# A change to a kernel

A Trainium2 kernel in raw Bass. Each change is traced through the code before it is run; then its result is given, and at the end why.

## The inputs

The reference program's inputs, by name, type and shape:

~~~text
x: float32 [2, 64, 64, 256]
L0_conv_Wq: float32 [256, 256]
L0_conv_Wk: float32 [256, 256]
L0_conv_Wv1: float32 [256, 256]
L0_conv_Wv2: float32 [256, 256]
L0_conv_Wo: float32 [256, 256]
L0_conv_ln_agg_g: float32 [256]
L0_conv_ln_agg_b: float32 [256]
L0_conv_W1: float32 [256, 512]
L0_conv_b1: float32 [512]
L0_conv_W2: float32 [512, 256]
L0_conv_b2: float32 [256]
L0_conv_ln_out_g: float32 [256]
L0_conv_ln_out_b: float32 [256]
L1_conv_mh_in_w: float32 [1160, 256]
L1_conv_mh_conv_w: float32 [640, 1, 4]
L1_conv_mh_conv_b: float32 [640]
L1_conv_mh_dt_bias: float32 [8]
L1_conv_mh_A_log: float32 [8]
L1_conv_mh_D: float32 [8]
L1_conv_mh_norm_w: float32 [512]
L1_conv_mh_out_w: float32 [256, 512]
L1_conv_mv_in_w: float32 [1160, 256]
L1_conv_mv_conv_w: float32 [640, 1, 4]
L1_conv_mv_conv_b: float32 [640]
L1_conv_mv_dt_bias: float32 [8]
L1_conv_mv_A_log: float32 [8]
L1_conv_mv_D: float32 [8]
L1_conv_mv_norm_w: float32 [512]
L1_conv_mv_out_w: float32 [256, 512]
L1_conv_fc_w: float32 [256, 1024]
L1_conv_fc_b: float32 [256]
~~~

## The kernel

This version passes the check below. Parts that the changes do not touch are left out, as marked.

~~~python
from contextlib import ExitStack
import concourse.bass as bass
from concourse import mybir
F32 = mybir.dt.float32
F32R = mybir.dt.float32r
ALU = mybir.AluOpType
ACT = mybir.ActivationFunctionType
AX_X = mybir.AxisListType.X
P = 128
BANK = 512
B, N, E = 2, 64, 256
H = 8
DK = E // H
PAIRS = H // 2
TOK = B * N * N
# ... lines 16 to 25 left out
NH = 8
HD = DI // NH
CT = DI // P
# ... lines 29 to 32 left out
L = 64
CHUNK = 512
TT = CHUNK // P
SEQS = CHUNK // L
NCHUNK = TOK // CHUNK
A_LOG_MAX = 80.0
def need(eng, sem, value):
    if isinstance(value, int) and value <= 0:
        return
    eng.wait_ge(sem, value)
def need_apart(eng, passed, *waits):
    for sem, value in waits:
        need(eng, sem, value)
    eng.sem_inc(passed, 1)
# ... lines 47 to 55 left out
class Chain:
    def __init__(self, eng, sem, base=0):
        self.eng, self.sem, self.base, self.n = eng, sem, base, 0
# ... lines 59 to 63 left out
    def wait(self):
        self.eng.wait_ge(self.sem, self.value())
# ... lines 66 to 82 left out
def block_attention(nc, x, W, qk_dram, v_dram, out_dram, raw, head):
# ... lines 84 to 99 left out
    with ExitStack() as ctx:
        t_ = Tools(nc, ctx, "att")
        sb, sem = t_.sb, t_.sem
        bank = t_.banks(NB)
# ... lines 104 to 113 left out
            wqk_ = {n: e_.sb(f"wqk_{n}", [P, 2, KT, E], F32R) for n in ("hi", "lo")}
# ... lines 115 to 122 left out
            wv_ = {n: e_.sb(f"wv_{n}", [P, KT, 2 * E], F32R) for n in ("hi", "lo")}
            xT = {n: [e_.sb(f"xT{u}_{n}", [P, KT, CHUNK], F32R) for u in range(2)] for n in ("hi", "lo")}
# ... lines 125 to 146 left out
        o_copied, o_stored = sem("o_copied"), [sem(f"o_stored{u}") for u in range(2)]
# ... lines 148 to 179 left out
        def _(sp):
# ... lines 181 to 192 left out
            def store(c, e):
# ... lines 194 to 196 left out
                for d8 in range(STRIP_D // 2 if c * N + (e + 1) * EB == NC * N else STRIP_D):
                    sp.dma_start(rows.rearrange("(x d) (i j) -> d x i j", d=STRIP_D, i=EB)[d8],
                                 ev[e % 2][d8:P:16, :, d8 * N:(d8 + 1) * N]).then_inc(o_stored[e % 2], 16)
# ... lines 200 to 227 left out
            for u in range(2):
                sp.wait_ge(o_stored[u], 16 * STRIP_D * (B * PAIRS * N // EB // 2))
            sp.wait_ge(head_loaded, 16 * HEAD)
        PIECES = [(lo, min(lo + BANK // N, DD)) for lo in range(0, DD, BANK // N)]
# ... lines 232 to 236 left out
        def wait_for_att(eng, t):
            if t == 0:
                eng.wait_ge(t_by_dve, N // JB // 2)
                eng.wait_ge(v_done, XN * TT)
            if t % STEPS == 0:
                eng.wait_ge(t_copied, att_copied(t // STEPS))
# ... lines 243 to 275 left out
        def _(dve):
# ... lines 277 to 281 left out
            def invert(n, k):
                js = slice(k * JK, (k + 1) * JK)
                dve.wait_ge(exped, n * NK + k + 1)
                if n == 0 or k >= SUMS_BY_ACT:
                    dve.tensor_reduce(rsum[:, js, :], raw[:, js, :, :], AX_X, ALU.add).then_inc(summed, 1)
# ... lines 287 to 292 left out
            def split_w(n):
                src, loaded, parts = ((wqk[:, :, :, :], qk_w_loaded, wqk_),
                                      (wv[:, :, :, :].rearrange("p k v n -> p k (v n)"), v_w_loaded, wv_))[n]
                hi, lo = (parts[h][:] for h in ("hi", "lo"))
                dve.wait_ge(loaded, 32)
                dve.tensor_copy(hi, src).then_inc(w_split, 1)
                dve.wait_ge(w_split, 2 * n + 1)
                dve.tensor_tensor(lo, src, hi, ALU.subtract).then_inc(w_split, 1)
            def xT_lo(u):
                if u < 2 * XN:
                    for k in range(KT):
                        dve.wait_ge(xT_hi_ready, 2 * u + k + 1)
                        dve.tensor_tensor(xT["lo"][u % 2][:, k, :], T_[u // XN][k], xT["hi"][u % 2][:, k, :],
                                          ALU.subtract).then_inc(xT_lo_ready, 1)
# ... lines 307 to 467 left out
        def _(act):
            act.wait_ge(w_zeroed, 2)
            act.wait_ge(kb_zeroed, 2)
            def load_q(n, piece):
                need(act, scored, n * NG)
                b, cols = piece % B, N * N // 4
                lo = piece // B * cols
                act.dma_start(q[b * 64:(b + 1) * 64, lo:lo + cols],
                              qk_dram[n * 64:(n + 1) * 64, b * N * N + lo:b * N * N + lo + cols]).then_inc(q_loaded, 16)
            def load_k_part(n, c, b):
                need(act, scored, n * NG + (c - 1) * (KL // LB))
                for h2 in range(2):
                    lo = (2 * b + h2) * DK
# ... lines 481 to 510 left out
            def copy_att(n, g):
# ... lines 512 to 515 left out
                act.activation(att[n % 2][:, :, g * JB:(g + 1) * JB],
                               X_[g % 2][:, :].rearrange("p (j m) -> p m j", j=JB), ACT.Copy).then_inc(t_copied, 1)
            def turn_v2_of_pool(c):
                act.wait_ge(v2_loaded, c * 32 + 32)
                need(act, av_by_pool, (c - 1) * (N // 2))
                act.activation(v2sb[c % 2][:, :, :], v2raw[:, DD:], ACT.Copy).then_inc(v2_in_sb, 1)
            def turn_v2(c, i):
# ... lines 523 to 528 left out
                lo, hi = PIECES[i]
                act.activation(v2d[:, lo:hi], v2raw[:, lo:hi], ACT.Copy).then_inc(v2_in_ps, 1)
            def build(c, k):
# ... lines 532 to 535 left out
                for h2 in range(2):
                    r = slice(h2 * N, (h2 + 1) * N)
                    act.activation(w[k % 2][r, :, :, h2 * 16:h2 * 16 + STRIP_D],
                                   v1[half][r, (k % 4) * WB:(k % 4 + 1) * WB, :]
                                   .rearrange("p i (s d) -> p i s d", s=STRIPS), ACT.Copy).then_inc(w_built, 1)
            def evict(c, i):
# ... lines 542 to 545 left out
                act.activation(ev[e % 2][:, i % EB, :], bank[(c * N + i) % NB][:, :], ACT.Copy).then_inc(o_copied, 1)
# ... lines 547 to 550 left out
            def xT_hi(u):
                if u < 2 * XN:
# ... lines 553 to 556 left out
                    for k in range(KT):
                        act.wait_ge(transposed, 2 * u + k + 1)
                        act.activation(xT["hi"][u % 2][:, k, :], T_[u // XN][k], ACT.Copy).then_inc(xT_hi_ready, 1)
            def evict_qk(t, m):
# ... lines 561 to 563 left out
                act.activation(qk[t % 2][:, m, :], Q_[(4 * t + m) % 6], ACT.Copy).then_inc(qk_by[0], 1)
            def evict_v(v, tile):
# ... lines 566 to 568 left out
                act.activation(vs[v % 2][:, tile, :], bank[(TT * v + tile) % NB][:, :], ACT.Copy).then_inc(v_by[0], 1)
            def load_head(i):
                if i == 0:
                    act.wait_ge(turned, PAIRS * (N // JB))
                    for u in range(2):
                        act.wait_ge(o_stored[u], ((NC - 2) * (N // EB // 2) + CHUNK // N // EB) * 16 * STRIP_D)
# ... lines 575 to 588 left out
            def store_last():
                act.wait_ge(o_copied, NC * N)
                rows = out_dram[(PAIRS - 1) * 2 * DK:, (B * N - EB) * N:].rearrange("(x d) (i j) -> d x i j", d=STRIP_D, i=EB)
                for d8 in range(STRIP_D // 2, STRIP_D):
                    act.dma_start(rows[d8], ev[1][d8:P:16, :, d8 * N:(d8 + 1) * N]).then_inc(o_stored[1], 16)
# ... lines 594 to 671 left out
        self.wf = [{v: t_.sb(f"wf{d}_{v}", [P, CT, E], F32R) for v in ("hi", "lo")} for d in range(2)]
        self.xT_hi, self.xT_lo = (t_.sb(f"xT_{v}", [P, KT, CHUNK], F32R) for v in ("hi", "lo"))
# ... lines 674 to 676 left out
def block_mlp(nc, x, attn_dram, x1, mamba, carried, head):
    with ExitStack() as ctx:
        t_ = Tools(nc, ctx, "mlp")
        sb, sem = t_.sb, t_.sem
        bank = t_.banks()
        WO_, HID_, OUT_ = bank[0:2], bank[2:6], bank[6:8]
        ORDER = (2, 3, 0, 1)
        HN = TOK // P // 2
# ... lines 685 to 689 left out
        hT = {n: [sb(f"hT{u}_{n}", [P, KT, CHUNK], F32R) for u in range(2)] for n in ("hi", "lo")}
        w1_ = {n: sb(f"w1_{n}", [P, KT, F], F32R) for n in ("hi", "lo")}
# ... lines 692 to 716 left out
        o_stored = [sem(f"o_stored{u}") for u in range(2)]
# ... lines 718 to 731 left out
        def _(sp):
# ... lines 733 to 738 left out
            def store(c, u):
                sp.wait_ge(o_ready, c + 1)
                sp.dma_start(rows_out[c], o[u][:, :, :]).then_inc(o_stored[u], 16)
# ... lines 742 to 764 left out
            for u in range(2):
                sp.wait_ge(o_stored[u], NCHUNK // 2 * 16)
        @block.gpsimd
        def _(pool):
# ... lines 769 to 771 left out
            for k in range(KT):
                pool.tensor_copy(w1_["hi"][:, k], w1[:, k]).then_inc(w1_split, 1)
            pool.wait_ge(w1_split, KT)
            for k in range(KT):
                pool.tensor_tensor(w1_["lo"][:, k], w1[:, k], w1_["hi"][:, k], ALU.subtract).then_inc(w1_split, 1)
            def split_first_x1():
                pool.wait_ge(x1T_copied, KT)
                pool.tensor_copy(carried.xT_hi[:, :, :], x1T[:, :, :]).then_inc(x0_hi_ready, 1)
# ... lines 780 to 795 left out
            for d in range(2):
                pool.tensor_tensor(fcw[d][:, 0:KT, :], fcw[d][:, 0:KT, :], fcw[d][:, KT:, :], ALU.add).then_inc(fc_summed, 1)
        @block.tensor
        def _(pe):
# ... lines 800 to 817 left out
            def turn_x1(c):
                if c < 0:
                    return
                pe.wait_ge(o_ready, c + 1)
                pe.wait_ge(hid_ready, FT * min(c + 2, NCHUNK))
                need(pe, rows_copied, c)
                need(pe, raw_copied, 2 * c)
                for k in range(KT):
                    for t in range(TT):
                        mm = pe.transpose(HID_[k][:, t * P:(t + 1) * P], o[c % 2][:, t, k * P:(k + 1) * P], ident[:, :])
                    mm.then_inc(x1_turned, 1)
# ... lines 829 to 871 left out
            def fold(d):
                pe.wait_ge(fc_summed, d + 1)
                pe.wait_ge(*(hT_lo_ready, 2 * NCHUNK) if d == 0 else (hid_ready, FT * NCHUNK))
# ... lines 875 to 896 left out
        def _(act):
# ... lines 898 to 901 left out
            def copy_hT(c, u):
                for k in range(KT):
                    act.wait_ge(h_turned, 2 * c + k + 1)
                    act.activation(hT["hi"][u][:, k, :], WO_[k][:, :], ACT.Copy).then_inc(hT_hi_ready, 1)
            def copy_x1T(c):
# ... lines 907 to 911 left out
                for k in range(KT):
                    act.wait_ge(x1_turned, 2 * c + k + 1)
                    act.activation(x1T[:, k, :], HID_[k][:, :], ACT.Copy).then_inc(x1T_copied, 1)
            def copy_rows(c):
# ... lines 916 to 919 left out
                act.activation(raw_rows[:, :], HID_[0][:, 0:P], ACT.Copy).then_inc(rows_copied, 1)
            def copy_raw(c):
# ... lines 922 to 924 left out
                for d in range(2):
                    act.activation(raw[d][:, c * TT:(c + 1) * TT, :],
                                   HID_[1][:, 0:P].rearrange("p (t h) -> p t h", t=TT)[:, :, d * NH:(d + 1) * NH],
                                   ACT.Copy).then_inc(raw_copied, 1)
# ... lines 929 to 941 left out
            for c in range(NCHUNK):
# ... lines 943 to 951 left out
                if c == 11:
                    act.wait_ge(x_ready, 1)
                    act.activation(step_["e"][:, 0:HN, :], step_["e"][:, 0:HN, :], ACT.Exp, scale=-1.0).then_inc(e_ready, 1)
                if c == 13:
                    act.wait_ge(u_ready, 1)
                    act.activation(step_["lnu"][:, 0:HN, :], step_["u"][:, 0:HN, :], ACT.Ln).then_inc(ln_ready, 1)
# ... lines 958 to 960 left out
            for c in (NCHUNK - 2, NCHUNK - 1):
# ... lines 962 to 964 left out
                if c == NCHUNK - 2:
                    act.wait_ge(fold_w_loaded, 16 * 6)
                    for d in range(2):
                        act.wait_ge(folded, d + 1)
                        for m in range(CT):
                            act.activation(carried.wf[d]["hi"][:, m, :], FOLD_[d][m // 2][:, (m % 2) * E:(m % 2 + 1) * E],
                                           ACT.Copy, scale=normw[d][:, m:m + 1]).then_inc(wf_hi_ready, 1)
# ... lines 972 to 974 left out
        def _(dve):
            def wide(v):
                return v[:, :].unsqueeze(1).broadcast_to((P, TT, E))
            def layer_norm(n, c, chain, v, out, gain, bias, done):
# ... lines 979 to 993 left out
                dve.tensor_tensor(out[:, :, :], out[:, :, :], wide(bias), ALU.add).then_inc(done, 1)
            def front(c, u):
# ... lines 996 to 998 left out
                for half in range(2):
                    dve.wait_ge(wo_done, 2 * c + half + 1)
                    s = slice(2 * half, 2 * half + 2)
                    dve.tensor_tensor(h[u][:, s, :], WO_[half][:, :].rearrange("p (t e) -> p t e", t=2),
                                      xin[u][:, s, :], ALU.add).then_inc(added, 1)
# ... lines 1004 to 1010 left out
                        dve.tensor_tensor(hT["lo"][u][:, k, :], WO_[k][:, :], hT["hi"][u][:, k, :], ALU.subtract)\
                            .then_inc(hT_lo_ready, 1)
            def back(c, u):
                chain = Chain(dve, b_chain, c * LINKS[1])
                dve.tensor_tensor(hb[u][:, :, :], h[u][:, :, :], wide(row["b2"]), ALU.add).then_inc(b2_added, 1)
                dve.wait_ge(b2_added, c + 1)
                for half in range(2):
                    dve.wait_ge(w2_done, 2 * c + half + 1)
                    s = slice(2 * half, 2 * half + 2)
                    dve.tensor_tensor(hb[u][:, s, :], OUT_[half][:, :].rearrange("p (t e) -> p t e", t=2),
                                      hb[u][:, s, :], ALU.add).then_inc(w2_added, 1)
# ... lines 1022 to 1027 left out
            def softplus(c):
# ... lines 1029 to 1037 left out
                if c == 10:
                    dve.wait_ge(raw_copied, NCHUNK)
                    dve.tensor_tensor(s["x"], raw[0][:, 0:HN, :], per_head(dtb[0], HN), ALU.add).then_inc(dt_chain, 1)
# ... lines 1041 to 1043 left out
                if c == 12:
                    dve.wait_ge(e_ready, 1)
                    dve.tensor_scalar(s["u"], s["e"], 1.0, None, ALU.add).then_inc(dt_chain, 1)
                    dve.wait_ge(dt_chain, 2)
                    dve.scalar_tensor_tensor(out=s["d"], in0=s["u"], scalar=-1.0, in1=s["e"],
                                             op0=ALU.add, op1=ALU.subtract).then_inc(u_ready, 1)
                if c == 14:
# ... lines 1051 to 1054 left out
                    dve.tensor_tensor(s["lnu"], s["lnu"], s["d"], ALU.subtract).then_inc(dt_chain, 1)
                    dve.wait_ge(dt_chain, 4)
                    dve.scalar_tensor_tensor(out=dt[0][:, 0:HN, :], in0=s["x"], scalar=0.0, in1=s["lnu"],
                                             op0=ALU.max, op1=ALU.add).then_inc(dt_chain, 1)
                    dve.wait_ge(dt_chain, 5)
                    dve.wait_ge(nega_chain, 6)
                    dve.tensor_tensor(s["u"], dt[0][:, 0:HN, :], per_head(nega[0], HN), ALU.mult).then_inc(prod_ready, 1)
            front(0, 0)
            low_of_hT(0, 0)
            for c in range(NCHUNK):
                if c + 1 < NCHUNK:
                    front(c + 1, 1 - c % 2)
                back(c, c % 2)
                softplus(c)
            dve.wait_ge(fold_w_loaded, 16 * 6)
            for d in range(2):
                dve.wait_ge(wf_hi_ready, CT * d + CT)
                for m in range(CT):
                    dve.scalar_tensor_tensor(out=carried.wf[d]["lo"][:, m, :],
                                             in0=FOLD_[d][m // 2][:, (m % 2) * E:(m % 2 + 1) * E],
                                             scalar=normw[d][:, m:m + 1], in1=carried.wf[d]["hi"][:, m, :],
                                             op0=ALU.mult, op1=ALU.subtract)
def block_mamba(nc, W2, x1, out, prev, carried, dt_dram):
    with ExitStack() as ctx:
        t_ = Tools(nc, ctx, "mb")
        sb, sem = t_.sb, t_.sem
        bank = t_.banks()
        PR_ = bank[0:3]
        G_ = bank[3]
        YA_, YB_ = bank[4:6], bank[6:8]
        O_ = bank[4:8]
        PAIR = SEQS // 2
        NT = TOK // P
# ... lines 1088 to 1093 stand in the diff
        ones = sb("ones", [P, 1])
        neghalf = sb("neghalf", [P, TT])
        win_hi, win_lo = carried.win_hi, carried.win_lo
        raw, dtt, step_of_dt, dtb, nega = carried.raw, carried.dt, carried.step, carried.dtb, carried.nega
        wf, xT_hi, xT_lo = carried.wf, carried.xT_hi, carried.xT_lo
        cw, cb = [[sb(f"{n}{d}", shape) for d in range(2)] for n, shape in (("cw", [P, GR, TAPS]), ("cb", [P, GR]))]
        dhead = [sb(f"dhead{d}", [P, NH]) for d in range(2)]
        dskip = [sb(f"dskip{d}", [P, NH, L]) for d in range(2)]
        bias = sb("bias", [P, E])
        xin = [sb(f"xin{u}", [P, TT, E]) for u in range(2)]
        ot = [sb(f"ot{u}", [P, TT, E]) for u in range(2)]
# ... lines 1105 to 1108 left out
        xtok = sb("xtok", [P, PAIR, DI])
        dAb = sb("dAb", [P, PAIR, NH * L])
        inj = sb("inj", [P, PAIR, NH, L])
        S = sb("S", [P, PAIR, NH * L])
        y_ = {n: sb(f"y_{n}", [P, CT, CHUNK], F32R) for n in ("hi", "lo")}
# ... lines 1114 to 1128 left out
        o_stored = [sem(f"o_stored{u}") for u in range(2)]
        turned, xT_copied, x_split, proj_done = sem("turned"), sem("xT_copied"), sem("x_split"), sem("proj_done")
        seeded, tapped, conv_done = sem("seeded"), sem("tapped"), sem("conv_done")
        bc_silued, x_silued, z_silued = sem("bc_silued"), sem("x_silued"), sem("z_silued")
        xtok_done, xtok_copied, g_done = sem("xtok_done"), sem("xtok_copied"), sem("g_done")
        inj_ready, scanned, s_ready = sem("inj_ready"), sem("scanned"), sem("s_ready")
        skip_set, skip_added = sem("skip_set"), sem("skip_added")
        y_done, y_read, squared = sem("y_done"), sem("y_read"), sem("squared")
        y_hi_ready, y_lo_ready = [sem(f"y_hi_ready{n}") for n in range(2)], sem("y_lo_ready")
        sq_halved, sq_added, col_done, col_read, rstd_ready = (sem("sq_halved"), sem("sq_added"), sem("col_done"),
# ... lines 1139 to 1146 stand in the diff
        NG = len(GROUPS)
        XORDER = [g[1] for g in GROUPS if g[0] == "x"]
        X_GROUP = [i for i, g in enumerate(GROUPS) if g[0] == "x"]
        Z_GROUP = [i for i, g in enumerate(GROUPS) if g[0] == "z"]
        XTOK_BANK = (1, 2, 0, 1)
        def way(c):
            return c // NCHUNK
        def io_value(c):
# ... lines 1155 to 1160 stand in the diff
        grid = {n: a.rearrange("(b h c t q) e -> b q h c t e", b=B, h=N, t=2, q=2)
                for n, a in (("x", x1), ("o", out), ("p", prev), ("d", dt_dram[2]))}
        block = ctx.enter_context(nc.Block())
        @block.sync
        def _(sp):
            def move(name, c, tile, to_dram, done):
                if way(c) == 0:
# ... lines 1168 to 1170 left out
                for b in range(B):
                    for q in range(2):
                        a = tile[q * L:(q + 1) * L, 2 * b:2 * b + 2, :]
                        d = grid[name][b, q, :, c - NCHUNK]
                        sp.dma_start(*((d, a) if to_dram else (a, d))).then_inc(done, 16)
            def load_x1(c):
                if c < ALL:
                    need(sp, turned, 2 * (c - 2))
                    move("x", c, xin[c % 2], False, in_loaded[c % 2])
            def load_prev(c):
                if NCHUNK <= c < ALL:
                    if c == NCHUNK:
                        for u in range(2):
                            sp.wait_ge(o_stored[u], NCHUNK // 2 * 16)
                    sp.wait_ge(o_stored[c % 2], io_value(c - 2))
                    move("p", c, ot[c % 2], False, pv_loaded[c % 2])
            def load_decay(c):
                if c < ALL:
                    need(sp, scanned, PAIR * c)
                    for q in range(2):
                        src = dt_dram[way(c)].rearrange("(g q n) -> g q n", g=4, q=2)[c % NCHUNK // 4, q]
                        n = PAIR * NH * L
                        sp.dma_start(dAb[q * L:(q + 1) * L, :, :].rearrange("p a n -> p (a n)"),
                                     src[(c % 4) * n:(c % 4 + 1) * n].partition_broadcast(L))\
# ... lines 1195 to 1204 left out
            store_decay(0, 0, HN)
            for d, w in enumerate(W2):
                sp.dma_start(dhead[d][:, :], w["D"].partition_broadcast(P)).then_inc(skip_loaded, 16)
            sp.dma_start(bias[:, :], W2[0]["fc_b"].partition_broadcast(P)).then_inc(skip_loaded, 16)
            sp.wait_ge(dA_stored, 16)
            load_decay(0)
            load_x1(2)
# ... lines 1212 to 1218 stand in the diff
                load_x1(k + 3)
                load_decay(k + 2)
                for n, (d, n0, n1, at) in enumerate(PARTS):
                    if k == at["store"]:
# ... lines 1223 to 1225 left out
                if k == 2:
                    sp.wait_ge(raw_stored, 16)
                    for b in range(B):
                        for q in range(2):
# ... lines 1230 to 1235 stand in the diff
        def _(pool):
            make_identity(pool, ident, const_set)
            pool.memset(ones[:, :], 1.0).then_inc(const_set, 1)
            pool.memset(neghalf[:, :], -0.5).then_inc(const_set, 1)
            pool.wait_ge(const_set, NCONST - 2)
            for q in range(2):
                r = slice(q * L, (q + 1) * L)
                pool.tensor_copy(diag[r, :], ident[r, r]).then_inc(const_set, 1)
            pool.wait_ge(const_set, NCONST)
            def inject(c):
                if c in (NCHUNK // 2, NCHUNK):
                    pool.wait_ge(dt_ready, c // (NCHUNK // 2))
                for p in range(PAIR):
                    pool.tensor_tensor(inj[:, p], diag[:, :].unsqueeze(1).broadcast_to((P, NH, L)),
                                       dtt[way(c)][:, c % NCHUNK * PAIR + p, :].unsqueeze(2).broadcast_to((P, NH, L)), ALU.mult)\
                        .then_inc(inj_ready, 1)
            def root(c):
                pool.wait_ge(col_read, c + 1)
                need(pool, out_read, TT * c)
                pool.tensor_tensor(rstd[:, :], ms[:, :], neghalf[:, :], ALU.pow).then_inc(rstd_ready, 1)
            def y_hi(c):
                need(pool, out_done, TT * c)
                pool.wait_ge(y_read, 4 * c + 2)
                pool.tensor_copy(y_["hi"][:, 0:2, :], y[:, 0:2, :]).then_inc(y_hi_ready[0], 1)
            def y_lo(c, half):
                pool.wait_ge(y_hi_ready[half], c + 1)
                s = slice(2 * half, 2 * half + 2)
                pool.tensor_tensor(y_["lo"][:, s, :], y[:, s, :], y_["hi"][:, s, :], ALU.subtract).then_inc(y_lo_ready, 1)
            def add_skip(c, *pairs):
                for p in pairs:
                    pool.wait_ge(s_ready, PAIR * c + p + 1)
                    pool.tensor_tensor(S[:, p, :], S[:, p, :], dskip[way(c)][:, :, :].rearrange("p h t -> p (h t)"), ALU.add)\
                        .then_inc(skip_added, 1)
            inject(0)
            pool.wait_ge(skip_loaded, 16 * 3)
            for d in range(2):
                pool.tensor_tensor(dskip[d][:, :, :], diag[:, :].unsqueeze(1).broadcast_to((P, NH, L)),
                                   dhead[d][:, :].unsqueeze(2).broadcast_to((P, NH, L)), ALU.mult).then_inc(skip_set, 1)
            pool.wait_ge(scanned, PAIR)
            inject(1)
            pool.wait_ge(skip_set, 2)
# ... lines 1277 to 1292 stand in the diff
            def turn_first_decay():
                pe.wait_ge(first_zeroed, 2)
                for g in range(HN // 16):
                    mm = pe.transpose(G_[:, g * P:(g + 1) * P], step_of_dt["u"][:, g * 16:(g + 1) * 16, :]
                                      .rearrange("p n h -> p (n h)"), ident[:, :])
                mm.then_inc(first_turned, 1)
            def turn_decay(n, b):
                _, n0, n1, _ = PARTS[n]
                pe.wait_ge(dA_zeroed, 2 * n + 2)
                for g in range((n1 - n0) // 16):
                    mm = pe.transpose(b[:, g * P:(g + 1) * P], step_of_dt["u"][:, n0 + g * 16:n0 + (g + 1) * 16, :]
                                      .rearrange("p n h -> p (n h)"), ident[:, :])
                mm.then_inc(dA_turned, 1)
# ... lines 1306 to 1313 stand in the diff
            def group(c, i):
                kind, m, col, b = GROUPS[i]
                if i == 0:
                    need(pe, x_split, 2 * c)
                if kind == "z":
                    if m > 0:
                        pe.wait_ge(z_silued, CT * c + m)
                elif 0 < m < CT:
                    pe.wait_ge(conv_done, GR * c + m)
                xT_, win_ = {"hi": xT_hi, "lo": xT_lo}, {"hi": win_hi[way(c)], "lo": win_lo[way(c)]}
                for n, (k, x, w) in enumerate([(k, xn, wn) for k in range(KT) for xn, wn in SPLIT]):
                    mm = pe.matmul(PR_[b][:, :], win_[w][:, k, col:col + P], xT_[x][:, k, :],
                                   start=(n == 0), stop=(n == 3 * KT - 1))
                mm.then_inc(proj_done, 1)
            def turn_x(c):
                pe.wait_ge(x_silued, CT * c + CT)
                for p in range(PAIR):
                    if p == 0:
                        pe.wait_ge(conv_done, GR * c + 4)
                    elif p == 1:
                        pe.wait_ge(z_silued, CT * c + CT)
                        for n, (_, _, _, at) in enumerate(PARTS):
                            if c == at["store"] + 1:
# ... lines 1337 to 1339 left out
                    else:
                        pe.wait_ge(xtok_copied, PAIR * c + 1)
                    for m in range(CT):
                        mm = pe.transpose(PR_[XTOK_BANK[p]][:, m * P:(m + 1) * P], xc[:, m, p * P:(p + 1) * P],
                                          ident[:, :])
                    mm.then_inc(xtok_done, 1)
            def products_of_b_c(c):
                pe.wait_ge(bc_silued, 2 * c + 2)
                need(pe, s_ready, PAIR * c)
                for s in range(SEQS):
                    mm = pe.matmul(G_[(s % 2) * L:(s % 2 + 1) * L, (s // 2) * L:(s // 2 + 1) * L],
                                   bc[:, 0, s * L:(s + 1) * L], bc[:, 1, s * L:(s + 1) * L], start=True, stop=True)
                mm.then_inc(g_done, 1)
            def y_products(c):
                pe.wait_ge(skip_added, PAIR * c + PAIR)
                pe.wait_ge(xtok_copied, PAIR * c + PAIR)
                for half in range(2):
                    if half == 1:
                        need(pe, y_read, 4 * c)
                    for q in range(2):
                        if c > 0:
                            pe.wait_ge(out_read, TT * (c - 1) + 2 * half + q + 1)
                        r = slice(q * L, (q + 1) * L)
                        for hp in range(2):
                            for p in range(PAIR):
                                for h2 in range(2):
                                    h = 4 * half + 2 * hp + h2
                                    col = (hp * PAIR + p) * L
                                    mm = pe.matmul((YA_, YB_)[half][q][h2 * HD:(h2 + 1) * HD, col:col + L],
                                                   xtok[r, p, h * HD:(h + 1) * HD], S[r, p, h * L:(h + 1) * L],
                                                   start=True, stop=True)
                        mm.then_inc(y_done, 1)
            def project_hi(c, half):
                pe.wait_ge(y_hi_ready[half], c + 1)
                for t in range(TT):
                    if half == 0 and t % 2 == 0:
                        pe.wait_ge(y_read, 4 * c + t + 2)
                    for m in (2 * half, 2 * half + 1):
                        for wn in ("hi", "lo"):
                            pe.matmul(O_[t][:, 0:E], y_["hi"][:, m, t * P:(t + 1) * P], wf[way(c)][wn][:, m, :],
                                      start=(m == 0 and wn == "hi"), stop=False)
            def project_lo(c):
                pe.wait_ge(y_lo_ready, 2 * c + 2)
                for t in range(TT):
                    for m in range(CT):
                        mm = pe.matmul(O_[t][:, 0:E], y_["lo"][:, m, t * P:(t + 1) * P], wf[way(c)]["hi"][:, m, :],
                                       start=False, stop=(m == CT - 1))
                    mm.then_inc(out_done, 1)
            def columns(c):
                pe.wait_ge(sq_added, c + 1)
                for t in range(TT):
                    mm = pe.matmul(O_[-1][:, E + t:E + t + 1], sq[:, 0, t * P:(t + 1) * P], ones[:, :], start=True, stop=True)
                mm.then_inc(col_done, 1)
            group(0, 0)
            pe.wait_ge(const_set, NCONST)
# ... lines 1395 to 1400 stand in the diff
                        group(k + 1, i)
                        if i == 4 and k > 0:
                            project_lo(k - 1)
                            columns(k - 1)
                if k == ALL - 1:
# ... lines 1406 to 1409 left out
                for n, (_, _, _, at) in enumerate(PARTS):
                    if k == at["store"]:
                        pe.wait_ge(z_silued, CT * (k + 2))
                        turn_decay(n, PR_[2])
                if k + 1 < ALL:
                    turn_x(k + 1)
# ... lines 1416 to 1422 stand in the diff
                    project_hi(k, 1)
            project_lo(ALL - 1)
            columns(ALL - 1)
        @block.scalar
        def _(act):
            def copy_x1(c):
# ... lines 1429 to 1435 stand in the diff
                act.activation(cv[:, m, :], PR_[j % 2][:, :], ACT.Copy, scale=cw[way(c)][:, m, TAPS - 1:TAPS])\
                    .then_inc(seeded, 1)
            def silu_z(c, m):
                need(act, sq_halved, c - 1)
                act.wait_ge(proj_done, NG * c + Z_GROUP[m] + 1)
                act.activation(zs[c % 2][:, m, :], PR_[2][:, :], ACT.Silu).then_inc(z_silued, 1)
            def silu_bc(c):
                act.wait_ge(conv_done, GR * c + 1)
                need(act, g_done, c)
                for n in range(2):
                    r = slice(n * DS, (n + 1) * DS)
                    act.activation(bc[:, n, :], cv[r, CT, :], ACT.Silu, bias=cb[way(c)][r, CT:CT + 1]).then_inc(bc_silued, 1)
            def silu_x(c, m):
                need(act, xtok_done, PAIR * c)
                act.wait_ge(conv_done, GR * c + m + 2)
                act.activation(xc[:, m, :], cv[:, m, :], ACT.Silu, bias=cb[way(c)][:, m:m + 1]).then_inc(x_silued, 1)
            def copy_xtok(c):
                need(act, y_done, 4 * c)
                for p in range(PAIR):
                    act.wait_ge(xtok_done, PAIR * c + p + 1)
                    act.activation(xtok[:, p, :], PR_[XTOK_BANK[p]][:, :], ACT.Copy).then_inc(xtok_copied, 1)
            def y_hi(c):
                need(act, out_done, TT * c)
                act.wait_ge(y_read, 4 * c + 4)
                act.activation(y_["hi"][:, 2:4, :], y[:, 2:4, :], ACT.Copy).then_inc(y_hi_ready[1], 1)
            def square(c, half):
                act.wait_ge(y_read, 4 * c + 2 * half + 2)
                s = slice(2 * half, 2 * half + 2)
                act.activation(zs[c % 2][:, s, :], y[:, s, :], ACT.Square).then_inc(squared, 1)
            def exp_negative(n):
                _, n0, n1, _ = PARTS[n]
# ... lines 1467 to 1469 left out
            def log_and_inverse(n):
                _, n0, n1, _ = PARTS[n]
                act.wait_ge(u_ready, n + 1)
                act.activation(step_of_dt["lnu"][:, n0:n1, :], step_of_dt["u"][:, n0:n1, :], ACT.Ln).then_inc(ln_ready, 1)
                act.wait_ge(ln_ready, n + 1)
                act.activation(step_of_dt["r"][:, n0:n1, :], step_of_dt["lnu"][:, n0:n1, :], ACT.Exp, scale=-1.0)\
                    .then_inc(r_ready, 1)
            def decay_of(n):
                _, n0, n1, _ = PARTS[n]
                act.wait_ge(prod_ready, n + 1)
                act.activation(step_of_dt["u"][:, n0:n1, :], step_of_dt["u"][:, n0:n1, :], ACT.Exp).then_inc(dA_ready, 1)
            def copy_dAT(n, b):
                _, n0, n1, _ = PARTS[n]
# ... lines 1483 to 1485 left out
                act.activation(dAT[:, 0:g, :], b[:, 0:g * P].rearrange("p (g n) -> p g n", g=g), ACT.Copy)\
                    .then_inc(dAT_ready, 1)
            act.wait_ge(first_turned, 1)
            act.activation(dAT[:, 0:2, :], G_[:, 0:2 * P].rearrange("p (g n) -> p g n", g=2), ACT.Copy)\
                .then_inc(first_ready, 1)
            act.wait_ge(w_loaded, 16 * 4)
            for k in range(-1, ALL):
                c = k + 1
                if c < ALL:
# ... lines 1495 to 1500 left out
                    silu_x(c, 0)
                    seed(c, 3)
                    silu_x(c, 1)
                    silu_z(c, 2)
# ... lines 1505 to 1521 stand in the diff
                        exp_negative(n)
                    if k == at["log"]:
# ... lines 1524 to 1529 stand in the diff
                for q in range(2):
                    dve.memset(step_of_dt["u"][q * L:q * L + 1, 0:HN, :], 0.0).then_inc(first_zeroed, 1)
            def parts_of(n):
                d, n0, n1, _ = PARTS[n]
                return d, n1 - n0, {name: t[:, n0:n1, :] for name, t in step_of_dt.items()}, slice(n0, n1)
            def add_bias(n):
# ... lines 1536 to 1538 left out
                dve.tensor_tensor(s["x"], raw[d][:, r, :], per_head(dtb[d], count), ALU.add).then_inc(dt_chain, 1)
# ... lines 1540 to 1544 left out
            def one_plus(n):
                d, count, s, r = parts_of(n)
                dve.wait_ge(e_ready, n + 1)
                dve.tensor_scalar(s["u"], s["e"], 1.0, None, ALU.add).then_inc(dt_chain, 1)
            def rounded_off(n):
                d, count, s, r = parts_of(n)
                dve.wait_ge(dt_chain, DT_LINKS * n + 2)
                dve.scalar_tensor_tensor(out=s["d"], in0=s["u"], scalar=-1.0, in1=s["e"],
                                         op0=ALU.add, op1=ALU.subtract).then_inc(u_ready, 1)
# ... lines 1554 to 1558 left out
            def exact_log(n):
                d, count, s, r = parts_of(n)
                dve.wait_ge(dt_chain, DT_LINKS * n + 3)
                dve.tensor_tensor(s["lnu"], s["lnu"], s["d"], ALU.subtract).then_inc(dt_chain, 1)
            def softplus(n):
                d, count, s, r = parts_of(n)
                dve.wait_ge(dt_chain, DT_LINKS * n + 4)
                dve.scalar_tensor_tensor(out=dtt[d][:, r, :], in0=s["x"], scalar=0.0, in1=s["lnu"],
                                         op0=ALU.max, op1=ALU.add).then_inc(dt_ready, 1)
# ... lines 1568 to 1572 left out
            def steps_of_dt(k):
                for n, (_, _, _, at) in enumerate(PARTS):
# ... lines 1575 to 1582 left out
                    if k == at["dr"]:
                        rounded_off_by_u(n)
                    if k == at["lnu"]:
# ... lines 1586 to 1588 left out
                    if k == at["prod"]:
                        dt_times_a(n)
            def zero_first(n):
                d, count, s, r = parts_of(n)
                dve.wait_ge(dA_ready, n + 1)
                for q in range(2):
                    dve.memset(s["u"][q * L:q * L + 1, :, :], 0.0).then_inc(dA_zeroed, 1)
# ... lines 1596 to 1602 stand in the diff
                if back == 1:
                    dve.wait_ge(seeded, GR * c + j + 1)
                else:
                    dve.wait_ge(tapped, 2 * (GR * c + j) + back - 1)
                dst = cv[:, m, :].rearrange("p (s t) -> p s t", s=SEQS)[:, :, back:]
                src = PR_[j % 2][:, :].rearrange("p (s t) -> p s t", s=SEQS)[:, :, 0:L - back]
                dve.scalar_tensor_tensor(out=dst, in0=src, scalar=cw[way(c)][:, m, TAPS - 1 - back:TAPS - back], in1=dst,
                                         op0=ALU.mult, op1=ALU.add)\
                    .then_inc(conv_done if back == TAPS - 1 else tapped, 1)
            def scan(c, p):
                if p == 0:
                    dve.wait_ge(dAb_loaded, 32 * (c + 1))
                    need(dve, y_done, 4 * c)
                dve.wait_ge(inj_ready, PAIR * c + p + 1)
                dve.tensor_tensor_scan(S[:, p, :], dAb[:, p, :], inj[:, p].rearrange("p h t -> p (h t)"),
                                       0.0, ALU.mult, ALU.add).then_inc(scanned, 1)
            def times_g(c, p):
                dve.wait_ge(g_done, c + 1)
                dve.wait_ge(scanned, PAIR * c + p + 1)
                v = S[:, p, :].rearrange("p (h t) -> p h t", h=NH)
                dve.tensor_tensor(v, v,
                                  G_[:, p * L:(p + 1) * L].unsqueeze(1).broadcast_to((P, NH, L)), ALU.mult)\
                    .then_inc(s_ready, 1)
            def gate(c, half):
                if half == 0:
                    need(dve, y_lo_ready, 2 * c)
                    need(dve, squared, 2 * c)
                dve.wait_ge(z_silued, CT * c + 2 * half + 2)
                y_half, z_half = [v[:, 2 * half:2 * half + 2, :].rearrange("p m n -> p (m n)")
                                  .rearrange("p (g q t) -> p q g t", q=2, t=L) for v in (y, zs[c % 2])]
                for q in range(2):
                    dve.wait_ge(y_done, 4 * c + 2 * half + q + 1)
                    dve.tensor_tensor(y_half[:, q], (YA_, YB_)[half][q][:, :].rearrange("p (g t) -> p g t", t=L),
                                      z_half[:, q], ALU.mult).then_inc(y_read, 1)
            def halve_squares(c):
                dve.wait_ge(squared, 2 * c + 2)
                need(dve, col_done, c)
                dve.tensor_tensor(sq[:, :, :], zs[c % 2][:, 0:2, :], zs[c % 2][:, 2:4, :], ALU.add).then_inc(sq_halved, 1)
            def add_squares(c):
                dve.wait_ge(sq_halved, c + 1)
                dve.tensor_tensor(sq[:, 0, :], sq[:, 0, :], sq[:, 1, :], ALU.add).then_inc(sq_added, 1)
            def mean_square(c):
                dve.wait_ge(col_done, c + 1)
                dve.tensor_scalar(ms[:, :], O_[-1][:, E:E + TT], 1.0 / DI, EPS, ALU.mult, ALU.add).then_inc(col_read, 1)
            def scale_out(c, t):
                if t == 0:
                    if way(c):
                        dve.wait_ge(pv_loaded[c % 2], 64 * ((c - NCHUNK) // 2 + 1))
                    dve.wait_ge(rstd_ready, c + 1)
                    if c >= 2:
                        dve.wait_ge(o_stored[c % 2], io_value(c - 2))
                dve.wait_ge(out_done, TT * c + t + 1)
# ... lines 1655 to 1663 stand in the diff
                        zero_first(n)
                def spare(what, *args):
                    if what is scale_out and k >= 1:
                        scale_out(k - 1, *args)
# ... lines 1668 to 1676 stand in the diff
                spare(times_g, 1)
                spare(times_g, 2)
                taps((2, 1), (2, 2), (2, 3))
                if k >= 1:
                    mean_square(k - 1)
                spare(times_g, 3)
                if k == -1:
                    scan(c, 0)
                taps((3, 1), (3, 2), (3, 3))
                if k == -1:
                    scan(c, 1)
                for t in range(TT):
                    spare(scale_out, t)
                taps((4, 1), (4, 2), (4, 3))
                if k == 0:
                    dve.wait_ge(skip_loaded, 16 * 3)
# ... lines 1693 to 1701 stand in the diff
                    halve_squares(k)
# ... lines 1703 to 1713 stand in the diff
    qk = scratch("qk_t", (2 * E, TOK))
    v = scratch("v", (TOK, 2 * E))
    mixed = scratch("mixed_t", (E, TOK))
    x1 = scratch("x1", (TOK, E))
    by_rows = scratch("by_rows", (TOK, E))
# ... lines 1719 to 1765 left out
~~~

## The check

Each version is built for the chip and then run in the instruction-level simulator with its race detector on. The run must end, and the outputs must be finite and agree with the reference within bounds. A version can fail by a data race, a semaphore race, a deadlock, NaN or inf, wrong values, a read of memory that it has not written, or a refusal by the build. The simulator fills memory that was never written with NaN and refuses most reads of bytes that still belong to an earlier tile.

## Change 1, to the kernel above

~~~diff
--- before.py
+++ after.py
@@ -1088,6 +1088,7 @@
         GR = CT + 1
         HN = NT // 2
         ALL = 2 * NCHUNK
+        LAST = ALL - 1
         DT_LINKS = 4
         ident = sb("ident", [P, P])
         diag = sb("diag", [P, L])
@@ -1139,8 +1140,8 @@
                                                                sem("col_read"), sem("rstd_ready"))
         out_done, out_read = sem("out_done"), sem("out_read")
         NCONST = 6
-        PARTS = [(0, HN, NT, dict(x=-1, e=-1, exp=0, u=1, d=1, log=2, dr=3, lnu=3, dt=4, prod=4, decay=4, store=5)),
-                 (1, 0, NT, dict(x=6, e=7, exp=7, u=8, d=8, log=8, dr=9, lnu=10, dt=11, prod=12, decay=12, store=13))]
+        PARTS = [(0, HN, NT, dict(x=-1, e=-1, exp=-1, u=0, d=0, log=1, dr=2, lnu=2, dt=3, prod=3, decay=4, store=5)),
+                 (1, 0, NT, dict(x=5, e=5, exp=6, u=7, d=7, log=8, dr=9, lnu=10, dt=11, prod=11, decay=12, store=13))]
         GROUPS = [("x", CT, XB0 + CT * P, 0)]
         for m in range(CT):
             GROUPS += [("x", m, XB0 + m * P, (m + 1) % 2), ("z", m, m * P, 2)]
@@ -1155,6 +1156,12 @@
             n = c // 2 + 1
             rows_only = min(n, NCHUNK // 2)
             return 16 * rows_only + 64 * (n - rows_only)
+        def store_last(eng, b):
+            for q in range(2):
+                eng.dma_start(grid["o"][b, q, :, LAST - NCHUNK], ot[LAST % 2][q * L:(q + 1) * L, 2 * b:2 * b + 2, :])\
+                    .then_inc(o_stored[LAST % 2], 16)
+        def X1T_(c):
+            return (O_[0], O_[1]) if c == 1 else (PR_[2], PR_[0])
         def x1_value(c):
             return io_value(c) - 16 * (c % 2 == 0)
         rows = {n: a.rearrange("(c t p) e -> c p t e", t=TT, p=P) for n, a in (("x", x1), ("o", prev))}
@@ -1212,7 +1219,7 @@
             load_decay(1)
             sp.dma_start(dt_dram[2].rearrange("(n p) h -> p n h", p=P), raw[1][:, :, :]).then_inc(raw_stored, 16)
             for k in range(ALL + 1):
-                if k > 0:
+                if 0 < k < ALL:
                     sp.wait_ge(out_read, TT * k)
                     move("o", k - 1, ot[(k - 1) % 2], True, o_stored[(k - 1) % 2])
                 load_prev(k)
@@ -1230,6 +1237,8 @@
                             for t in range(2):
                                 dst = raw[1][q * L:(q + 1) * L].rearrange("p (c b t) h -> p c b t h", b=B, t=2)
                                 sp.dma_start(dst[:, :, b, t], grid["d"][b, q, :, :, t]).then_inc(raw_v_loaded, 16)
+            sp.wait_ge(out_read, TT * LAST + 2)
+            store_last(sp, 0)
             for u in range(2):
                 sp.wait_ge(o_stored[u], io_value(ALL - 2 + u))
         @block.gpsimd
@@ -1277,16 +1286,14 @@
             add_skip(0, 0, 1, 2, 3)
             for k in range(ALL):
                 y_hi(k)
-                if k + 1 < ALL:
+                if k + 1 < LAST:
                     pool.wait_ge(scanned, PAIR * (k + 2))
-                y_lo(k, 0)
-                y_lo(k, 1)
-                if k + 1 < ALL:
+                    y_lo(k, 0)
+                    y_lo(k, 1)
                     add_skip(k + 1, 0, 1)
                 root(k)
-                if k + 1 < ALL:
+                if k + 1 < LAST:
                     add_skip(k + 1, 2, 3)
-                if k + 2 < ALL:
                     inject(k + 2)
         @block.tensor
         def _(pe):
@@ -1306,8 +1313,8 @@
             def turn_x1(c):
                 pe.wait_ge(in_loaded[c % 2], x1_value(c))
                 for k in range(KT):
-                    need(pe, xtok_copied, PAIR * (c - 1) + 2 + k)
-                    b = PR_[(2, 0)[k]]
+                    need(pe, xtok_copied, PAIR * (c - 1) + 2 + k if c > 1 else 0)
+                    b = X1T_(c)[k]
                     for t in range(TT):
                         mm = pe.transpose(b[:, t * P:(t + 1) * P], xin[c % 2][:, t, k * P:(k + 1) * P], ident[:, :])
                     mm.then_inc(turned, 1)
@@ -1395,6 +1402,7 @@
             turn_first_decay()
             for i in range(1, NG):
                 group(0, i)
+            turn_x1(1)
             for k in range(-1, ALL):
                 if k >= 0 and k + 1 < ALL:
                     for i in range(NG):
@@ -1416,7 +1424,7 @@
                     if k == -1:
                         pe.wait_ge(first_ready, 1)
                     products_of_b_c(k + 1)
-                if k + 2 < ALL:
+                if 0 <= k < ALL - 2:
                     turn_x1(k + 2)
                 if k >= 0:
                     project_hi(k, 0)
@@ -1429,7 +1437,7 @@
                 need(act, proj_done, NG * c)
                 for k in range(KT):
                     act.wait_ge(turned, 2 * (c - 1) + k + 1)
-                    act.activation(xT_hi[:, k, :], PR_[(2, 0)[k]][:, :], ACT.Copy).then_inc(xT_copied, 1)
+                    act.activation(xT_hi[:, k, :], X1T_(c)[k][:, :], ACT.Copy).then_inc(xT_copied, 1)
             def seed(c, j):
                 m = XORDER[j]
                 act.wait_ge(proj_done, NG * c + X_GROUP[j] + 1)
@@ -1505,17 +1513,22 @@
                     seed(c, 4)
                     silu_x(c, 2)
                     silu_z(c, 3)
+                    if c == 0:
+                        copy_x1(1)
                     silu_x(c, 3)
                     for n, (_, _, _, at) in enumerate(PARTS):
                         if k == at["store"]:
                             copy_dAT(n, PR_[2])
                     copy_xtok(c)
+                if k == LAST:
+                    square(k, 0)
                 if k >= 0:
                     y_hi(k)
-                if k + 2 < ALL:
+                if 0 <= k < ALL - 2:
                     copy_x1(k + 2)
                 if k >= 0:
-                    square(k, 0)
+                    if k < LAST:
+                        square(k, 0)
                     square(k, 1)
                 for n, (_, _, _, at) in enumerate(PARTS):
                     if k == at["exp"]:
@@ -1524,6 +1537,8 @@
                         log_and_inverse(n)
                     if k == at["decay"]:
                         decay_of(n)
+            act.wait_ge(out_read, TT * LAST + 4)
+            store_last(act, 1)
         @block.vector
         def _(dve):
             def zero_first_part():
@@ -1596,7 +1611,7 @@
             def split_x1(c):
                 for k in range(KT):
                     dve.wait_ge(xT_copied, 2 * (c - 1) + k + 1)
-                    dve.tensor_tensor(xT_lo[:, k, :], PR_[(2, 0)[k]][:, :], xT_hi[:, k, :], ALU.subtract)\
+                    dve.tensor_tensor(xT_lo[:, k, :], X1T_(c)[k][:, :], xT_hi[:, k, :], ALU.subtract)\
                         .then_inc(x_split, 1)
             def tap(c, j, back):
                 m = XORDER[j]
@@ -1655,9 +1670,18 @@
                 dve.scalar_tensor_tensor(out=ot[c % 2][:, t, :], in0=O_[t][:, 0:E],
                                          scalar=rstd[:, t:t + 1], in1=ot[c % 2][:, t, :] if way(c) else bias[:, :],
                                          op0=ALU.mult, op1=ALU.add).then_inc(out_read, 1)
+            def y_lo(c, half):
+                dve.wait_ge(y_read, 4 * c + 2 * half + 2)
+                dve.wait_ge(y_hi_ready[half], c + 1)
+                s = slice(2 * half, 2 * half + 2)
+                dve.tensor_tensor(y_["lo"][:, s, :], y[:, s, :], y_["hi"][:, s, :], ALU.subtract).then_inc(y_lo_ready, 1)
+            def add_skip(c, p):
+                dve.wait_ge(s_ready, PAIR * c + p + 1)
+                dve.tensor_tensor(S[:, p, :], S[:, p, :], dskip[way(c)][:, :, :].rearrange("p h t -> p (h t)"), ALU.add)\
+                    .then_inc(skip_added, 1)
             zero_first_part()
             steps_of_dt(-1)
-            for k in range(-1, ALL):
+            for k in range(-1, LAST):
                 c = k + 1
                 for n, (_, _, _, at) in enumerate(PARTS):
                     if k == at["store"]:
@@ -1668,9 +1692,8 @@
                     if what is times_g and k >= 0:
                         times_g(k, *args)
                 def taps(*which):
-                    if c < ALL:
-                        for j, back in which:
-                            tap(c, j, back)
+                    for j, back in which:
+                        tap(c, j, back)
                 taps((0, 1), (0, 2), (0, 3))
                 spare(times_g, 0)
                 taps((1, 1), (1, 2), (1, 3))
@@ -1693,9 +1716,8 @@
                 for half in range(2):
                     if k >= 0:
                         gate(k, half)
-                if c < ALL:
-                    for p in range(PAIR - 1) if k >= 0 else (2,):
-                        scan(c, p)
+                for p in range(PAIR - 1) if k >= 0 else (2,):
+                    scan(c, p)
                 if k + 2 < ALL:
                     split_x1(k + 2)
                 if k >= 0:
@@ -1703,11 +1725,27 @@
                     add_squares(k)
                 if k >= 0:
                     steps_of_dt(k)
-                if c < ALL:
-                    scan(c, PAIR - 1)
-            mean_square(ALL - 1)
+                scan(c, PAIR - 1)
+            y_lo(LAST - 1, 0)
+            y_lo(LAST - 1, 1)
+            for p in range(PAIR):
+                times_g(LAST, p)
+            add_skip(LAST, 0)
+            add_skip(LAST, 1)
+            mean_square(LAST - 1)
+            add_skip(LAST, 2)
+            add_skip(LAST, 3)
             for t in range(TT):
-                scale_out(ALL - 1, t)
+                scale_out(LAST - 1, t)
+            gate(LAST, 0)
+            gate(LAST, 1)
+            y_lo(LAST, 0)
+            y_lo(LAST, 1)
+            halve_squares(LAST)
+            add_squares(LAST)
+            mean_square(LAST)
+            for t in range(TT):
+                scale_out(LAST, t)
 def build(nc, T, out):
     def scratch(name, shape):
         return nc.dram_tensor(name, shape, F32, kind="Internal").ap()
~~~

### Trace

1. The hunks in order.
- `LAST = ALL - 1`. With TOK = 8192 and CHUNK = 512: NCHUNK = 16, ALL = 32, LAST = 31, TT = 4, SEQS = 8, PAIR = 4.
- `PARTS`: most dt steps move one trip earlier; `decay` and `store` stay.
- `store_last(eng, b)`: two DMAs from `ot[1]` to `grid["o"]`, 16 each on `o_stored[1]`.
- `X1T_(c)`: chunk 1 uses `O_[0], O_[1]` (banks 4, 5); other chunks keep `PR_[2], PR_[0]`.
- SP loop: the store at k = ALL is dropped.
- SP tail: waits `out_read >= TT * LAST + 2`, stores b = 0.
- Pool loop: `y_lo`, `add_skip`, `inject` only for `k + 1 < LAST`.
- PE `turn_x1`: no `xtok_copied` wait for c = 1; banks from `X1T_`.
- PE: `turn_x1(1)` before the loop; in the loop only for `0 <= k < ALL - 2`.
- ACT: `copy_x1` reads `X1T_`; `copy_x1(1)` moves before `silu_x(0, 3)`; `square(LAST, 0)` goes before `y_hi`; `store_last(act, 1)`.
- DVE: `split_x1` reads `X1T_`; new `y_lo`, `add_skip`; the loop ends at k = 30; a written-out tail.

2. Pool against DVE on `y_lo_ready`. Pool runs `y_lo` for k = 0..29, giving 60. DVE adds chunks 30 and 31, giving 64, the value `project_lo(31)` waits for (`2 * c + 2`). Can DVE's increments pass Pool's? `gate(30, 0)` has `need(dve, y_lo_ready, 2 * c)` = 60 and precedes `y_lo(LAST - 1, 0)` on DVE, so all 60 have arrived first. `gate(31, 0)` waits 62, `project_lo(30)` waits 62; the increments 63 and 64 follow `gate(31, ·)`. The counts are unambiguous.

3. `skip_added`. Pool covers chunk 0 before the loop and k + 1 = 1..30 inside: 124. DVE adds chunk 31: 128 = `PAIR * 31 + PAIR`. Is the handover ordered? `gate(30, ·)` waits `y_done`, which follows `y_products(30)` and its wait `skip_added >= 124`. DVE's first increment therefore comes after Pool's last. Each DVE `add_skip` waits `s_ready >= PAIR * c + p + 1`, covering the same-engine read of `S[:, p, :]`. `dskip[1]` is written by Pool, which waits `skip_set >= 2` before its first `add_skip`, so the chain through `skip_added` covers the DVE read.

4. `inject`. `inject(k + 2)` runs for k ≤ 29, so up to `inject(31)`, the same range as `k + 2 < ALL` before. The dropped wait `scanned >= PAIR * 32` at k = 30 only stood before `y_lo(30, ·)` and `add_skip(31, ·)`, and `inject` needed it only up to k = 29, where it remains. Pool at k = 30, 31 keeps `y_hi` and `root`.

5. The tail for cycles. DVE `y_lo(30, h)` waits `y_hi_ready[h] >= 31`. Pool's `y_hi(30)` needs `out_done >= 120` and `y_read >= 122`, both from PE trip 30 and DVE trip 30. ACT's `y_hi(30)` follows `copy_xtok(31)`, which needs `turn_x(31)` and `y_done >= 124`, neither dependent on the DVE tail. `times_g(31, p)` needs `g_done >= 32` from `products_of_b_c(31)`, which needs `s_ready >= 124`, reached in DVE trip 30. `mean_square(30)` waits `col_done >= 31`; `y_products(31)` waits `skip_added >= 128`, and `add_skip(LAST, 2)` comes after `mean_square(LAST - 1)`. This needs `columns(30)` before `y_products(31)` on PE. The lines under `if k == ALL - 1:` are left out. The passing DVE order also had `mean_square(30)` before `times_g(31, 3)`, which feeds the same wait, so that unchanged PE order must already put `columns(30)` first. `project_lo(30)` waits `y_lo_ready >= 62`, now given at the head of the DVE tail. No cycle appears.

6. `square(31, 0)` before `y_hi(31)`: it waits `y_read >= 126` and writes `zs[1][:, 0:2]`, last read by `gate(31, 0)`, whose increments make that count. `squared` still reaches 64 for `halve_squares(31)`.

7. The last stores. `grid` splits tokens as `(b h c t q)`, and `move` takes `tile[..., 2 * b:2 * b + 2, :]`. b = 0 reads t = 0, 1, complete at `out_read` = 126 = `TT * LAST + 2`; b = 1 reads t = 2, 3, complete at 128. `io_value(31)`: n = 16, rows_only = 8, 128 + 512 = 640, and the four new DMAs give the final 64. Could they be mixed up with `scale_out(31, 0)` waiting `io_value(29)` = 576? They are issued only after `out_read >= 126`, past that wait. SP's final wait for 640 covers ACT's two DMAs. The four DMAs write disjoint (b, q) rows.

8. `turn_x1(1)` into banks 4 and 5. Nothing earlier in this block writes them; the first other writer is `y_products(0)`, whose `out_read` wait is under `if c > 0`. Are `copy_x1(1)` and `split_x1(1)` finished reading by then? ACT: `y_products(0)` waits `xtok_copied >= 4`, and `copy_xtok(0)` follows `copy_x1(1)`. DVE: `split_x1(1)` sits in trip −1 and increments `x_split` to 2. In PE trip 0 the groups come first, and `group(1, 0)` has `need(pe, x_split, 2 * c)` = 2. The exact place of `y_products(k)` is left out. It also waits `skip_added >= 4`, which follows `times_g(0, 3)` in DVE trip 0, issued after `split_x1(1)`. Both paths order the write after the reads. Bank collision between ACT and DVE: `split_x1` waits `xT_copied` per k, as the Trainium skill's PSUM — Partial Sum Buffer demands for two engines on one bank.

9. `copy_x1(1)` overwrites `xT_hi` after `need(act, proj_done, NG * c)`, all groups of chunk 0. These need `z_silued` up to 3 and `conv_done`, whose producers precede this point on ACT. `turn_x1(1)` waits `in_loaded[1] >= x1_value(1)` = 16; the load lies in lines left out. `turned` still counts 2 per chunk from chunk 1. A removed side effect: `turn_x1(1)` no longer writes `PR_[2]`, `PR_[0]` in trip −1. `group(1, 0)` writes `PR_[0]`, read by `copy_xtok(0)` at p = 2 (`XTOK_BANK = (1, 2, 0, 1)`). Earlier the order came from `need(pe, xtok_copied, 2 + k)` in `turn_x1(1)`; that wait is now 0.

10. What orders `group(1, 0)` after `copy_xtok(0)`? Its only wait at i = 0 is `x_split >= 2`, from `split_x1(1)`, from `copy_x1(1)`, which now precedes `silu_x(0, 3)` and `copy_xtok(0)` on ACT. PE order: `turn_x(0)` (waits `xtok_copied >= 1` for p = 3), `products_of_b_c(0)` (`bc_silued`, `first_ready`, `s_ready >= 0`), then trip 0's `group(1, 0)`, with `GROUPS[0]` on bank 0. ACT's copy of p = 2 waits `xtok_done >= 3` and reads `PR_[0]`; PE knows only of `xtok_copied >= 1`. `split_x1(1)` follows `scan(0, 2)`, which waits on `dAb_loaded` and `inj_ready`, not on ACT's copies. The printed loop head `for i in range(NG):` leads directly to `group(k + 1, i)`. So the matmul into `PR_[0]` has no order against ACT's read. Likewise `group(1, 1)` writes `PR_[1]` (m = 0, no wait) against the copy of p = 3, and z group 0 writes `PR_[2]` against p = 1. In later trips `copy_x1(k + 2)` follows `copy_xtok`, and `turn_x1` waits on `xtok_copied`.

11. `PARTS`: each step keeps its order along the chain and waits by n. Steps at k = −1 are reached through `steps_of_dt(-1)`; `exp=-1` runs at the end of ACT trip −1. Part 1's x at k = 5 writes `step["x"]` after part 0's softplus at 3; `u` at 7 follows the store at 5. The waits of `add_bias` are left out.

12. Weighing. The tail and the stores close. The open fault is step 10: PE's `group(1, ·)` writes `PR_` banks with no semaphore path from `copy_xtok(0)`'s reads, on every schedule, early in the Mamba block. The expected first failure is a PSUM data race.

Verdict before the run: it fails with a data race (chance of passing: 10 in 100).

### Result

The version failed with a data race.

~~~text
PsumBankConflict: PSUM bank conflict (core 0): PE WRITE(mb_bank0) and the earlier Activation READ(mb_bank0) both use PSUM bank 0, partitions 0-31, and nothing orders them: the earlier instruction is Activation instruction #1788 and engine PE is only synchronized with Activation instructions through #1786.
Prior Instruction I-22946 : ACT Activation wait:S[mb_xtok_done]>=3 out=[dt.float32@mb_xtok_set+1024:[[2048, 128], [1, 512]]] in=[dt.float32@mb_bank0_set:[[512, 128], [1, 512]], 0, 1, 0] func=ActivationFunctionType.Copy  update:S[mb_xtok_copied]++1
Current Instruction I-15586 :  PE Matmult wait:S[mb_x_split]>=2 out=[dt.float32@mb_bank0_set:[[512, 128], [1, 512]]] in=[dt.float32r@dt_xT_hi_set:[[1024, 128], [1, 512]], dt.float32r@dt_win_hi0_set+1024:[[2304, 128], [1, 128]]] start_tensor_calc=True stop_tensor_calc=False tile_size=(128, 128) tile_position=(0, 0) 
~~~

## Trying a fix

Step 10 found this: PE's Matmult waiting `S[mb_x_split]>=2` is `group(1, 0)`; Activation #1788, writing `xtok` at 1024 (p = 2), still reads bank 0. #1786 is p = 0. A repair must make `group(1, 0)` wait for all four copies, covering banks 1 and 2 too.

~~~diff
--- before.py
+++ after.py
@@ -1323,4 +1323,5 @@
                 if i == 0:
                     need(pe, x_split, 2 * c)
+                    need(pe, xtok_copied, PAIR * c)
                 if kind == "z":
                     if m > 0:
~~~

`xtok_copied >= 4` puts every `PR_` write of chunk 1 after the four copies. No cycle arises: `copy_xtok(0)` needs only `turn_x(0)`, issued earlier on PE, and `copy_x1(1)` needs chunk 0's groups and `turn_x1(1)`. For later chunks the wait repeats what `x_split` already implies. The remaining risk is a fault that this early race hid, in the shifted `PARTS`, whose waits are partly left out, or the rewritten tail. Chance of passing: 82 in 100.

The patched version passed the check.

The pass confirms that no race is left between chunk 1's `PR_` writes and `copy_xtok(0)`; the patched version was not run on a chip. The patch cures the fault by a count on the reading activations. "must make `group(1, 0)` wait for all four copies" is too strong: it writes bank 0 only, where a count of 3 suffices. The fourth matters first to `group(1, 1)`, so the patch gives up an overlap with the last copy.

## Why change 1 failed

A matmul may write a PSUM bank only after semaphores, directly or through a chain, have shown that the other engines' last read of that bank, in the quadrants it writes, is complete. In the passing kernel two things gave that: `turn_x1(1)` waited `xtok_copied >= 2 + k`, up to 3, and `copy_x1(1)` stood after `copy_xtok(0)` on ACT, so `x_split >= 2` lay behind all four copies. The change removed both.

The Trainium skill, "PSUM — Partial Sum Buffer", says a TensorE write overlapping a ScalarE read in one bank and quadrant raises `PSUM_COLLISION` and mostly gives the reader wrong data, so a chip is exposed too (not run).

The trace in hindsight. The verdict before the run was right. Steps 9 and 10 decided it: step 9 saw that the `xtok_copied` wait of `turn_x1(1)` had become 0, and step 10 named the pair that the message reports. Each has a false detail that does not touch the verdict. Step 9 puts the producers of `conv_done` on ACT, but DVE's `tap` increments it; that `copy_x1(1)` does not block there follows from `silu_z(0, 3)`, just before it on ACT, which already waits `proj_done >= 9`. Step 10 gives `scan(0, 2)` a wait on `dAb_loaded`, but that wait stands under `if p == 0`, so `scan(0, 0)`, earlier on DVE, makes it and `scan(0, 2)` waits only `inj_ready`.

Step 10's other pairs, on `PR_[1]` and `PR_[2]`, were not reported; the count of 4 in the patched version orders them as well. Steps 5 and 8 rested on left-out PE lines, step 9 on the left-out load of chunk 1, step 11 on the waits of `add_bias`. The patched version keeps all of these unchanged and passes, which settles them for the check.

To carry over. When a wait is dropped or a copy is moved earlier on its engine, as in peeling off a pipeline's first trip, list every later PSUM write that was ordered through that wait or position. Check that each still has a semaphore path from the bank's last reader.
